# A change to a kernel

A Trainium2 kernel in raw Bass for eight cores. Each change is traced through the code before it is run; then its result is given, and at the end why.

## The inputs

From the reference program:

~~~python
kernel_name = 'mk_recurrent_d1_jaxref_1024_1282f0'
~~~

The reference program's inputs, by name, type and shape, before any split over the cores:

~~~text
L0_attn_hidden: float32 [16, 2048, 1024]
L0_attn_norm1_w: float32 [1024]
L0_attn_norm2_w: float32 [1024]
L0_attn_g_wq: float32 [1024, 1024]
L0_attn_g_kv_down: float32 [1024, 256]
L0_attn_g_k_up: float32 [256, 256]
L0_attn_g_v_up: float32 [256, 256]
L0_attn_g_wo: float32 [1024, 1024]
L0_attn_l_wq: float32 [1024, 1024]
L0_attn_l_wk: float32 [1024, 256]
L0_attn_l_wv: float32 [1024, 256]
L0_attn_l_wo: float32 [1024, 1024]
L0_ffn_W_fc: float32 [4096, 1024]
L0_ffn_b_fc: float32 [4096]
L0_ffn_A_fc: float32 [16, 1024]
L0_ffn_B_fc: float32 [4096, 16]
L0_ffn_W_proj: float32 [1024, 4096]
L0_ffn_b_proj: float32 [1024]
L0_ffn_A_proj: float32 [16, 4096]
L0_ffn_B_proj: float32 [1024, 16]
~~~

## The kernel

This version passes the check below. Parts that the changes do not touch are left out, as marked.

~~~python
import math
import numpy as np
import concourse.bass as bass
import concourse.mybir as mybir
from concourse.bass_utils import run_bass_kernel_spmd
F32 = mybir.dt.float32
F16 = mybir.dt.float16
BF16 = mybir.dt.bfloat16
I32 = mybir.dt.int32
AF = mybir.ActivationFunctionType
ALU = mybir.AluOpType
AXX = mybir.AxisListType.X
D = 1024
LAT = 256
T = 2048
NSEQ = 2
F = 4096
PI = math.pi
TWO_PI = 2.0 * math.pi
EPS_LN = 1e-5
EPS_RMS = 1e-6
BASES = (1000000.0, 10000.0)
MAGIC = 12582912.0
ACT_COMBO_SET = 6
ACT_TRIG_SET = 9
ACT_GELU_SET = 10
ACT_SILU_SET = 18
CALLS = [(0, 0), (1, 0), (0, 1), (1, 1)]
UNITS = [(s, a, sp) for s, a in CALLS for sp in range(4)]
# ... lines 30 to 46 left out
CORES = list(range(-1, 17))
EMPTY = {-1: 64, 16: 24}
STEPS = {c: 8 * len(steps(*UNITS[c][1:])) if 0 <= c < 16 else 0 for c in CORES}
PACE = {c: 3 if STEPS[c] == 24 else 1 for c in CORES}
TICKS = {c: STEPS[c] * PACE[c] or EMPTY[c] for c in CORES}
T0, N0 = {}, {}
_t = _n = 0
for _c in CORES:
    T0[_c], N0[_c] = _t, _n
    _t += TICKS[_c]
    _n += STEPS[_c]
T_END, N_STEPS = _t + 12, _n
STEP, TICK = [], []
for _c in range(16):
    _bl = steps(*UNITS[_c][1:])
    for _p in range(8):
        for _i, (_parts, _tri) in enumerate(_bl):
            TICK.append(T0[_c] + PACE[_c] * (len(STEP) - N0[_c]))
            STEP.append((_c, _p, _parts, _tri, _i == 0, _i == len(_bl) - 1))
STEP_AT = {_t: _n for _n, _t in enumerate(TICK)}
MASKS = [0]
for _s in STEP:
    MASKS.append(MASKS[-1] + (1 if _s[3] else 0))
PAIR_END = [_n for _n, _s in enumerate(STEP) if _s[5]]
def width(n):
    parts = STEP[n][2]
    return min(p[1] for p in parts), max(p[2] for p in parts)
LAG, HOLD = {1: 3, 3: 6}, {1: 4, 3: 7}
V_TICK, VALUES = [], {}
for _n, _s in enumerate(STEP):
    _t = TICK[_n] + LAG[PACE[_s[0]]]
    if _n > 0:
        _t = max(_t, V_TICK[-1] + (HOLD[PACE[_s[0]]] if _s[4] else 0))
    while len(VALUES.get(_t, [])) >= 2:
        _t += 1
    V_TICK.append(_t)
    VALUES.setdefault(_t, []).append(_n)
N_PT = 8
N_Q = 64
QUANT = {7: 10, 8: 5, 9: 6, 10: 7, 11: 6, 12: 7, 13: 6, 14: 6, 15: 11}
CHUNKS = {-1: [(0, _c) for _c in range(8)], 0: [(0, _c) for _c in range(8, 12)],
          1: [(0, _c) for _c in range(12, 16)], 2: [(1, _c) for _c in range(8)],
          3: [(1, _c) for _c in range(8, 16)]}
def piece_cost(kind, u):
    if kind in ("lat", "q", "o"):
        return [512] * 8
    if kind == "kv":
        return [256] * (4 if UNITS[u][1] == 0 else 16)
    if kind == "kt":
        return [128] * 2
    if kind in ("sc1", "sc2"):
        return [128]
    return [128] * 8
def project_pieces(u):
    lat = [("lat", u, lc) for lc in range(2)] if UNITS[u][1] == 0 else []
    tiles = [[("q", u, t, 0), ("q", u, t, 1), ("kv", u, t)] for t in range(4)]
    turns = [[("qt", u, t), ("kt", u, t)] for t in range(4)]
    return lat, tiles, turns
def pieces(c):
    o = [[("o", c - 1, t, 0), ("o", c - 1, t, 1)] for t in range(4)] if c >= 1 else [[], [], [], []]
    z = [[("st", c - 1, t)] for t in range(4)] if c >= 1 and UNITS[c - 1][1] == 0 else [[], [], [], []]
    turn = [[("xt", s, k)] for s, k in CHUNKS.get(c, [])]
    if c + 1 > 15:
        seq = o[0] + o[1] + o[2] + o[3]
    else:
        lat, p, x = project_pieces(c + 1)
        if c == -1:
            return (turn[0] + turn[1] + turn[2] + turn[3] + lat + p[0] + turn[4] + p[1] + x[0] + turn[5] + p[2]
                    + x[1] + turn[6] + p[3] + x[2] + turn[7] + x[3])
        if c == 7:
            seq = (o[0] + o[1] + z[0] + o[2] + z[1] + o[3] + z[2] + lat + p[0] + z[3] + p[1] + x[0] + p[2] + x[1]
                   + p[3] + x[2] + x[3])
        elif c == 8:
            seq = (p[0] + o[0] + o[1] + z[0] + o[2] + z[1] + o[3] + z[2] + p[1] + x[0] + z[3] + p[2] + x[1] + p[3]
                   + x[2] + x[3])
        else:
            seq = (lat + p[0] + o[0] + p[1] + x[0] + z[0] + o[1] + p[2] + x[1] + z[1] + o[2] + p[3] + x[2] + z[2]
                   + o[3] + x[3] + z[3])
    extra, lead, tail = turn, 0, len(seq) // 4 if turn else 0
    if c == 7:
        seq = [("sc1", 0), ("sc1", 1)] + seq[:4] + [("sc2", 0), ("sc2", 1)] + seq[4:]
        extra, lead = [[("lt", j)] for j in range(5)], len(seq) // 3
    if c in QUANT:
        q0 = sum(QUANT[k] for k in QUANT if k < c)
        extra = extra + [[("cor", q0 + i, 0), ("cor", q0 + i, 1)] for i in range(QUANT[c])]
    out, done = [], 0
    for i, pc in enumerate(seq):
        out.append(pc)
        while done < len(extra) and (done + 1) * (len(seq) - lead - tail) <= (i + 1 - lead) * len(extra):
            out += extra[done]
            done += 1
    return out
FOUR = (-1, 0, 4) + tuple(range(8, 17))
SLOT, FIRST, DONE = {}, {}, {}
FILL, LATEST = {}, {}
AFTER_STEPS, AFTER_PIECES = {}, {}
EMIT = {}
X_TICK = {}
for _c in CORES:
    FILL[_c] = pieces(_c)
    _costs = [(pc, piece_cost(pc[0], pc[1])) for pc in FILL[_c]]
    _total = sum(sum(k) for _, k in _costs)
    _room = TICKS[_c] - (5 if TICKS[_c] > 32 else 8)
    _spent, _tick = 0, T0[_c]
    for pc, ks in _costs:
        _bank = min((6, 7, 2, 3) if _c in FOUR else (6, 7), key=lambda b: LATEST[b][1] if b in LATEST else -1)
        _before = LATEST[_bank][0] if _bank in LATEST else None
        SLOT[pc] = (_bank, SLOT[_before][1] + 1 if _before else 0)
        LATEST[_bank] = (pc, len(SLOT))
        if _bank < 4 and _c > 0 and _c - 1 not in FOUR and (_c, _bank) not in AFTER_STEPS.values():
            AFTER_STEPS[pc] = (_c, _bank)
        early = T0[_c]
        if pc[0] in ("qt", "kt"):
            early = DONE[("kv",) + pc[1:]] + 7
        elif pc[0] == "o":
            early = V_TICK[N0[_c] - 1 if _c < 16 else N_STEPS - 1] + 4
        elif pc[0] == "st":
            early = DONE[("o",) + pc[1:] + (1,)] + 3
        elif pc[0] == "xt" and _c == -1:
            early = 7 + 3 * pc[2] + (8 if pc[2] > 3 else 0)
        elif pc[0] == "sc2":
            early = DONE[("sc1", pc[1])] + 3
        elif pc[0] == "lt":
            early = T0[7] + 34
        elif pc[0] == "cor" and pc[2] == 0 and pc[1] > 0:
            early = DONE[("cor", pc[1] - 1, 1)] + 4
        elif pc == ("cor", 0, 0):
            early = T0[7] + 82
        if pc[0] in ("lat", "q") and pc[1] not in X_TICK:
            _u, (_s, _a, _sp) = pc[1], UNITS[pc[1]]
            if _a == 0:
                X_TICK[_u] = max(DONE[("xt", _s, 4 * _sp + 3)] + 3, DONE[("kv", _u - 2, 3)] + 1 if _u > 1 else 0)
            else:
                X_TICK[_u] = T0[_u - 2] + 4
            early = max(early, X_TICK[_u] + 3)
        if _before:
            early = max(early, DONE[_before] + 1)
        for k in ks:
            while _tick < early or (_c >= 0 and _spent > (_tick - T0[_c] + 1) * _total / _room):
                _tick += 1
            FIRST.setdefault(pc, _tick)
            EMIT.setdefault(_tick, []).append(pc)
            _spent += k
        DONE[pc] = _tick
    if _c in FOUR and _c + 1 not in FOUR and _c < 16:
        AFTER_PIECES[N0[_c + 1] + 1 - N0[_c + 1] % 2] = [LATEST[b][0] for b in (2, 3)]
def fbank(pc):
    return SLOT[pc][0]
def fsem(pc):
    return (6, 7, 2, 3).index(SLOT[pc][0])
def fcount(pc):
    return SLOT[pc][1]
def score_pair(n):
    return n % 2 if STEP[n][0] not in FOUR else 0
AGENDA = {e: {} for e in ("DVE", "ACT", "POOL", "SP")}
def at(engine, tick, *item):
    AGENDA[engine].setdefault(tick, []).append(item)
for _P, _e in enumerate(PAIR_END):
    _t = V_TICK[_e]
    at("ACT", _t, "ln", _P)
    at("ACT", _t, "ex", _P)
    at("DVE", _t + 2, "mul", _P)
for _n, _s in enumerate(STEP):
    if _s[3]:
        at("POOL", TICK[_n] + 1, "mask", _n)
_last = -3
for _k in [k for c in sorted(CHUNKS) for k in CHUNKS[c]]:
    _t = max(_last + 3, FIRST[("xt",) + _k] - 7)
    _last = _t
    at("SP", _t if _k[1] > 3 or _k[0] else 0, "x_load", *_k)
    at("DVE", _t + 2, "ln_a", *_k)
    at("ACT", _t + 3, "ln_r", *_k)
    at("DVE", _t + 5, "ln_b", *_k)
    at("ACT", _t + 6, "ln_q", *_k)
    at("SP", _t + 6, "xn_store", *_k)
    assert FIRST[("xt",) + _k] >= _t + 5
W1_TICK = DONE[("xt", 0, 3)] + 1
for _k in range(11):
    at("ACT" if _k < 8 else "DVE", W1_TICK, "w1", _k)
at("DVE", W1_TICK, "table", 0)
for _k in range(2):
    at("ACT", DONE[("q", 0, 0, 1)] + 1, "sines", _k)
at("POOL", T0[0], "wo1")
N_W2 = 16
for _i in range(N_W2):
    _t = T0[3] + 7 * _i
    at("SP", _t, "w2_load", _i)
    at("DVE", _t + 3, "w2", _i)
    at("SP", _t + 4, "w2_store", _i)
_m0, _m1 = T0[4] + 8, T0[7] - 8
for _i in range(64):
    _t = _m0 + (_m1 - _m0) * _i // 64
    at("SP", _t, "mx_load", _i)
    at("DVE", _t + 1, "mx", _i)
N_LORA = 7
for _i in range(N_LORA):
    _t = T0[7] + 8 + 10 * _i
    at("SP", _t, "l_load", _i)
    at("DVE", _t + 5, "l_cast", _i)
at("SP", T0[7], "wq2")
for _i in range(4):
    at("SP", T0[15] + 2 + 8 * _i, "f_load", _i)
at("POOL", DONE[("o", 7, 3, 1)] + 1, "wo2")
for _i in range(N_Q):
    _t = FIRST[("cor", _i, 0)]
    at("SP", max(_t - 11, DONE[("lt", 4)] + 2), "q_load", _i)
    at("ACT", _t - 6, "q_round", _i)
    at("POOL", _t - 5, "q_int", _i, 0)
    at("POOL", _t - 4, "q_int", _i, 1)
    at("SP", DONE[("cor", _i, 1)] + 2, "q_store", _i)
for _u in range(1, 16):
    at("SP", X_TICK[_u], "x_turn", _u)
def by_scalar(pc):
    kind, u = pc[:2]
    if kind == "xt":
        return u == 0 and 4 <= pc[2] < 12
    return kind in ("lat", "cor") or (kind == "q" and u < 2) or (kind in ("kv", "qt", "kt") and u == 0)
for pc in SLOT:
    _d = DONE[pc]
    if by_scalar(pc):
        at("ACT", _d + 1, *pc)
    if pc[0] in ("lat", "cor"):
        pass
    elif pc[0] in ("q", "qt", "kt", "lt", "sc1", "sc2"):
        if not by_scalar(pc):
            at("DVE", _d + 1, *pc)
    elif pc[0] in ("xt", "st"):
        if not by_scalar(pc):
            at("DVE", _d + 1, *pc)
        at("SP", _d + 2, "turn_store", *pc)
    elif pc[0] == "kv":
        if not by_scalar(pc):
            at("DVE", _d + 1, *pc)
        at("DVE", _d + 1, "norm_a", *pc[1:])
        at("ACT", _d + 2, "norm_r", *pc[1:])
        at("DVE", _d + 3, "norm_b", *pc[1:])
        at("DVE", _d + 4, "turn", *pc[1:])
        at("DVE", _d + 5, "rope", *pc[1:])
    elif pc[0] == "o":
        at("DVE", _d + 1, *pc)
        if pc[3] == 0:
            at("SP", max(FIRST[pc] - 6, T0[pc[1]] + 5), "ld", pc[1], pc[2])
        else:
            if UNITS[pc[1]][1] == 0:
                at("ACT", _d + 2, "r2", pc[1], pc[2])
            at("SP", _d + 2, "st", pc[1], pc[2])
URGENT = {"mul": 1, "ln": 1, "ex": 1, "mask": 1, "ln_a": 2}
def agenda(engine, tick):
    return sorted(AGENDA[engine].get(tick, []), key=lambda it: URGENT.get(it[0], 0 if it in SLOT else 3))
class Count:
    def __init__(self, sem):
        self.sem, self.n = sem, 0
    def up(self, ins):
        ins.then_inc(self.sem, 1)
        self.n += 1
def build_program():
    nc = bass.Bass("TRN2", target_bir_lowering=False)
    def inp(name, shape):
        return nc.dram_tensor(name, shape, F32, kind="ExternalInput").ap()
    x = inp("x", [NSEQ, T, D])
    n1w, n2w = inp("norm1_w", [D]), inp("norm2_w", [D])
    g_wq, g_kvd = inp("g_wq", [D, D]), inp("g_kv_down", [D, LAT])
    g_kup, g_vup, g_wo = inp("g_k_up", [LAT, LAT]), inp("g_v_up", [LAT, LAT]), inp("g_wo", [D, D])
    l_wq, l_wk = inp("l_wq", [D, D]), inp("l_wk", [D, LAT])
    l_wv, l_wo = inp("l_wv", [D, LAT]), inp("l_wo", [D, D])
    W_fc, b_fc = inp("W_fc", [F, D]), inp("b_fc", [F])
    A_fc, B_fc = inp("A_fc", [16, D]), inp("B_fc", [F, 16])
    W_pj, b_pj = inp("W_proj", [D, F]), inp("b_proj", [D])
    A_pj, B_pj = inp("A_proj", [16, F]), inp("B_proj", [D, 16])
    out = nc.dram_tensor("out", [NSEQ, T, D], F32, kind="ExternalOutput").ap()
    def scratch(name, shape):
        return nc.dram_tensor(name, shape, BF16, kind="Internal").ap()
    xnd = scratch("xnd", [NSEQ * T, D])
    s1d = scratch("s1d", [NSEQ * T, D])
    sdd = scratch("sdd", [NSEQ * T, D])
    xnT, s1T = scratch("xnT", [32, 128, 1024]), scratch("s1T", [32, 128, 1024])
    wqT = scratch("wqT", [64, 128, 1024])
    w2d = scratch("w2d", [D, 1536])
    NCOL = 106368
    arena = nc.alloc_sbuf_tensor("arena", [128, NCOL], BF16)
    top = [0]
    def take(ncols, dtype=BF16, rows=(0, 128), dims=None):
        off = top[0]
        top[0] = off + ncols
        assert top[0] <= NCOL, top[0]
        ap = arena[rows[0]:rows[1], off:off + ncols]
        if dtype != BF16:
            ap = ap.bitcast(dtype)
        if dims is not None:
            kw = {f"f{i}": d for i, d in enumerate(dims)}
            ap = ap.rearrange(f"p ({' '.join(kw)}) -> p {' '.join(kw)}", **kw)
        return ap
    id_bf, id_f16, id_f32, ones_bf = take(128), take(128, F16), take(256, F32), take(64)
    ones_f32 = take(256, F32, rows=(0, 1))
    epsc, lncol, scl = take(16, F32), take(64, F32), take(16, F32)
    lnst = [take(16, F32) for _ in range(2)]
    P0 = top[0]
    w_off = top[0]
    wkv = take(4096)
    kvd = wkv[:, 0:2048].rearrange("p (k n) -> p k n", k=8)
    kup = wkv[:, 2048:2560].rearrange("p (k n) -> p k n", k=2)
    vup = wkv[:, 2560:3072].rearrange("p (k n) -> p k n", k=2)
    wk2 = wkv[:, 0:2048].rearrange("p (k n) -> p k n", k=8)
# ... lines 350 to 366 left out
    ptb = [take(1024, dims=(2, 512)) for _ in range(N_PT)]
    rec = take(1024, F32)
    qk = [take(1280, F16) for _ in range(2)]
    qkn, qks = take(1280, F16), take(1280, F16)
# ... lines 371 to 422 left out
    ps = nc.alloc_psum_tensor("ps", [128, 4096], F32)
    ps16 = ps[:].bitcast(F16)
    psbf = ps[:].bitcast(BF16)
    def bank(i):
        return ps[:, 512 * i:512 * (i + 1)]
    def sem(name):
        return nc.alloc_semaphore(name=name)
    def sems(name, n):
        return [nc.alloc_semaphore(name=f"{name}{i}") for i in range(n)]
    ones_set, pool_const, dve_const, n12_in = sem("ones_set"), sem("pool_const"), sem("dve_const"), sem("n12_in")
    freq_set, freq_ps, inv_set, tred_set, sin_set = (
        sem("freq_set"), sem("freq_ps"), sem("inv_set"), sems("tred_set", 2), sem("sin_set"))
    dve_seq, act_seq, pool_seq = sem("dve_seq"), sem("act_seq"), sem("pool_seq")
    w1_in, w1_set, kvw_set, wo1_in, wo2_in = sems("w1_in", 3), sem("w1_set"), sem("kvw_set"), sem("wo1_in"), sem("wo2_in")
    w2_in, w2_set, w2_st, wq2_in = sem("w2_in"), sem("w2_set"), sem("w2_st"), sem("wq2_in")
# ... lines 438 to 447 left out
    cos_set = sem("cos_set")
    qk_ps, exp_set, msk_set, pv_ps = sem("qk_ps"), sem("exp_set"), sem("msk_set"), sem("pv_ps")
    rec_set, mul_set = sem("rec_set"), sem("mul_set")
    ld_in, s_st, r2_ss, r2_set = sems("ld_in", 2), sems("s_st", 2), sem("r2_ss"), sem("r2_set")
    fx_in, wfc_in, wpj_in, b_in = sems("fx_in", 2), sems("wfc_in", 4), sems("wpj_in", 2), sem("b_in")
# ... lines 453 to 455 left out
    N_POOL, N_DVE = 5, 5
    N_PAIR = len(PAIR_END)
    def load_table(s, set_id):
        s.add_instruction(mybir.InstLoadActFuncSet(
            name=nc.get_next_instruction_name(), act_func_set_id=set_id, ins=[], outs=[]))
    def tile(u, t):
        s, a, sp = UNITS[u]
        return 4 * u + t, s, 4 * sp + t, 16 * s + 4 * sp + t
    turns = [pc for pc in SLOT if pc[0] in ("xt", "st")]
    def turn_no(pc):
        return turns.index(pc)
    def chunk(m):
        if m in (2, 3):
            return x_more[m - 2], m, 1
        return xb[m % 2], m % 2, (1 if m < 2 else m // 2)
    def normed(m):
        return xt_more[m - 2] if m in (2, 3) else xt[m % 2]
    def turned_in(pc):
        return xnf[0][:, pc[2]] if pc[0] == "xt" and pc[1] == 0 and pc[2] < 4 else tT[turn_no(pc) % 2]
# ... lines 475 to 488 left out
    def w_rows(w, k):
        return w[128 * k:128 * (k + 1), :]
    def quant_tile(w, i):
        if i < 32:
            return w[0][128 * i:128 * (i + 1), :]
        j = i - 32
        return w[1][128 * (j // 4):128 * (j // 4 + 1), 1024 * (j % 4):1024 * (j % 4 + 1)]
    def pe_program(t):
        def free(pc):
            if fcount(pc) > 0:
                t.wait_ge(fl_ev[fsem(pc)], fcount(pc))
            if pc in AFTER_STEPS:
                t.wait_ge(exp_set, N0[AFTER_STEPS[pc][0]])
        def full(pc, i):
            i.then_inc(fl_ps[fsem(pc)], 1)
        def input_in(u):
            if u == 0:
                for k in range(4):
                    pc = ("xt", 0, k)
                    t.wait_ge(fl_ev[fsem(pc)], fcount(pc) + 1)
            else:
                t.wait_ge(xnf_in[u % 2], 16 * ((u + 1) // 2))
        def lat(pc):
            _, u, lc = pc
            if lc == 0:
# ... lines 514 to 517 left out
            for k in range(8):
                i = t.matmul(bank(fbank(pc)), kvd[:, k, 128 * lc:128 * (lc + 1)], xnf[u % 2][:, :, k, :],
                             start=(k == 0), stop=(k == 7))
                if k == 7:
                    full(pc, i)
                yield
        def query(pc):
# ... lines 525 to 532 left out
            for k in range(8):
                i = t.matmul(bank(fbank(pc)), xnf[u % 2][:, tci, k, :],
                             wq[:, k, 512 * half:512 * (half + 1)], start=(k == 0), stop=(k == 7))
                if k == 7:
                    full(pc, i)
                yield
        def keyval(pc):
            _, u, tci = pc
            cols = slice(128 * tci, 128 * (tci + 1))
            free(pc)
            b = bank(fbank(pc))
            if UNITS[u][1] == 0:
                for lc in range(2):
                    t.wait_ge(fl_ev[fsem(("lat", u, lc))], fcount(("lat", u, lc)) + 1)
                for j, w in enumerate((kup, vup)):
                    for lc in range(2):
# ... lines 549 to 575 left out
        def project_out(pc):
            _, u, tci, half = pc
            if tci == 0 and half == 0:
                t.wait_ge(mul_set, 8 * (u + 1))
                if u == 0:
                    t.wait_ge(wo1_in, 16 * 4)
# ... lines 582 to 584 left out
            for k in range(8):
                i = t.matmul(bank(fbank(pc)), attn_m[u % 2][:, k, 128 * tci:128 * (tci + 1)],
                             wo[:, k, 512 * half:512 * (half + 1)], start=(k == 0), stop=(k == 7))
                if k == 7:
                    full(pc, i)
                yield
        def lora_turn(pc):
            j = pc[1]
            c0 = 1024 * fbank(pc)
            t.wait_ge(l_set, 1 if j < 4 else 2)
            free(pc)
            for k in range(8):
                i = t.transpose(psbf[0:16, c0 + 128 * k:c0 + 128 * (k + 1)],
                                lstg[:, 16 * (8 * j + k):16 * (8 * j + k + 1)], id_bf)
                if k == 7:
                    full(pc, i)
                yield
        def scale(pc):
            kind, wi = pc
            b = bank(fbank(pc))
            if kind == "sc1":
                t.wait_ge(mx_set, 32 * (wi + 1))
# ... lines 607 to 614 left out
        def correct(pc):
# ... lines 616 to 623 left out
            free(pc)
            b = bank(fbank(pc))
            for j in range(4):
                k = 4 * half + j
# ... lines 628 to 643 left out
        def turn_rows(pc):
# ... lines 645 to 654 left out
            for k in range(8):
# ... lines 656 to 658 left out
                yield
        kinds = {"lat": lat, "q": query, "kv": keyval, "qt": turned, "kt": turned, "o": project_out,
                 "lt": lora_turn, "sc1": scale, "sc2": scale, "cor": correct,
                 "xt": turn_rows, "st": turn_rows}
        def spare(c):
            for pc in FILL[c]:
                for _ in kinds[pc[0]](pc):
                    yield
        def scores(n):
            u, p, parts, tri, first, last = STEP[n]
            if n == N0[u]:
                last = {}
                for pc in [(kind, u, tci) for tci in range(4) for kind in ("kv", "qt", "kt")]:
                    last[fsem(pc)] = max(last.get(fsem(pc), 0), fcount(pc) + 1)
                for b in last:
# ... lines 674 to 679 left out
            for kc, s0, s1, q0 in parts:
                for h in range(2):
                    i = t.matmul(bank(2 * score_pair(n) + h)[:, s0:s1],
                                 k1f[u // 4 % 2][64 * h:64 * h + 64, p // 4, 128 * kc:128 * (kc + 1)],
                                 q1f[u % 2][64 * h:64 * h + 64, p, q0:q0 + s1 - s0], start=True, stop=True)
            i.then_inc(qk_ps, 1)
        def values(n):
# ... lines 687 to 691 left out
            if first and 8 * u + p > 0:
                t.wait_ge(mul_set, 8 * u + p)
            for j, (kc, s0, s1, q0) in enumerate(parts):
                for h in range(2):
                    t.matmul(bank(4)[64 * h:64 * h + 64, q0:q0 + s1 - s0],
                             vb[u // 4 % 2][:, kc, p // 4, 64 * h:64 * h + 64], ptb[n % N_PT][:, h, s0:s1],
                             start=(first and j == 0), stop=(last and j == len(parts) - 1))
# ... lines 699 to 702 left out
            for j, (s0, s1, q0) in enumerate(sums):
                for h in range(2):
                    i = t.matmul(bank(5)[64 * h:64 * h + 64, q0:q0 + s1 - s0], ones_bf, ptb[n % N_PT][:, h, s0:s1],
                                 start=(first and j == 0), stop=(last and j == len(sums) - 1))
            i.then_inc(pv_ps, 1)
        t.wait_ge(freq_set, 2)
        t.wait_ge(dve_const, N_DVE)
        t.matmul(bank(0)[:, 0:64], ones_f32, frow[0:1, 32:96], start=True, stop=True).then_inc(freq_ps, 1)
        t.wait_ge(pool_const, N_POOL)
        for c in CORES:
            work = spare(c)
            for tick in range(T0[c], T0[c] + TICKS[c]):
                for m in VALUES.get(tick, []):
                    values(m)
                if tick in STEP_AT:
                    scores(STEP_AT[tick])
                for _ in EMIT.get(tick, []):
                    next(work)
            for _ in work:
                raise AssertionError("work left over")
        for sp in range(8):
            t.wait_ge(fx_in[sp % 2], 16 * (sp // 2 + 1))
            for fk in range(32):
                n = 32 * sp + fk
                if sp == 0 and fk % 8 == 0:
                    t.wait_ge(wfc_in[fk // 8], 16)
                if sp == 0 and fk == 0:
                    t.wait_ge(mul_set, N_PAIR)
                    for b in LATEST:
                        t.wait_ge(fl_ev[fsem(LATEST[b][0])], fcount(LATEST[b][0]) + 1)
                if n >= 4:
                    t.wait_ge(gl_set, n - 3)
                for k in range(8):
                    i = t.matmul(bank(fk % 4), wfcT[:, fk, k, :], fx[sp % 2][:, :, k, :],
                                 start=(k == 0), stop=(k == 7))
                i.then_inc(fc_ps, 1)
            for tci in range(4):
                for half in range(2):
                    n = 8 * sp + 2 * tci + half
                    if n >= 4:
                        t.wait_ge(pj_ev, n - 3)
                    for fk in range(32):
                        if sp == 0 and tci == 0 and fk == 0:
                            t.wait_ge(wpj_in[half], 16)
                        if tci == 0 and half == 0 and (fk == 0 or fk >= 28):
                            t.wait_ge(gl_set, 32 * sp + max(fk + 1, 28))
                        i = t.matmul(bank(4 + n % 4), h2[:, fk, 128 * tci:128 * (tci + 1)],
                                     wpjT[:, 4 * half:4 * half + 4, fk // 8, fk % 8, :], start=(fk == 0), stop=(fk == 31))
                    i.then_inc(pj_ps, 1)
    def act_program(s_):
        seq = Count(act_seq)
        def rsqrt(src, tmp, dst, n, eps, done):
            seq.up(s_.activation(tmp, src, AF.Ln, scale=1.0 / n, bias=eps))
            s_.wait_ge(act_seq, seq.n)
            s_.activation(dst, tmp, AF.Exp, scale=-0.5).then_inc(done, 1)
        def exponent(n):
            q0, q1 = width(n)
            j = score_pair(n)
            s_.wait_ge(qk_ps, n + 1)
            if n >= N_PT:
                s_.wait_ge(pv_ps, n - N_PT + 1)
            s_.activation(ptb[n % N_PT][:, :, q0:q1],
                          ps[:, 1024 * j:1024 * (j + 1)].rearrange("p (h q) -> p h q", h=2)[:, :, q0:q1],
                          AF.Exp, scale=0.125).then_inc(exp_set, 1)
        def item(kind, *arg):
            if kind == "ln":
                P = arg[0]
                s_.wait_ge(pv_ps, PAIR_END[P] + 1)
                if P > 0:
                    s_.wait_ge(mul_set, P)
                seq.up(s_.activation(rec, bank(5), AF.Ln))
            elif kind == "ex":
                s_.wait_ge(act_seq, seq.n)
                s_.activation(rec, rec, AF.Exp, scale=-1.0).then_inc(rec_set, 1)
            elif kind == "lat":
                u, lc = arg
                pc = ("lat", u, lc)
                b = fsem(pc)
                s_.wait_ge(fl_ps[b], fcount(pc) + 1)
                if lc == 0 and u > 0:
                    last = ("kv", u - 1, 3)
                    s_.wait_ge(fl_ps[fsem(last)], fcount(last) + 1)
                s_.activation(latf[:, lc, :], bank(fbank(pc)), AF.Copy).then_inc(fl_ev[b], 1)
            elif kind in ("q", "kv"):
                n, s, c, m = tile(arg[0], arg[1])
                pc = (kind,) + arg
                b = fsem(pc)
                src = bank(fbank(pc))
                rcol = r1b[:, m:m + 1]
                s_.wait_ge(fl_ps[b], fcount(pc) + 1)
                s_.wait_ge(r1_set, m + 1)
                if kind == "q":
                    if n >= 2:
                        s_.wait_ge(nrm_set, n - 1)
                    s_.activation(qk[n % 2][:, 512 * arg[2]:512 * (arg[2] + 1)], src, AF.Copy,
                                  scale=rcol).then_inc(fl_ev[b], 1)
                else:
                    if arg[1] == 0:
                        for j in range(2):
                            s_.wait_ge(xn_st[j], 32)
                    s_.activation(qk[n % 2][:, 1024:1280], src[:, 0:256], AF.Copy, scale=rcol)
                    s_.activation(vb[0][:, c], src[:, 256:512].rearrange("p (a x) -> p a x", a=2), AF.Copy,
                                  scale=rcol).then_inc(fl_ev[b], 1)
            elif kind == "xt":
                pc = (kind,) + arg
                b = fsem(pc)
                c0 = 1024 * fbank(pc)
                j = turn_no(pc)
                s_.wait_ge(fl_ps[b], fcount(pc) + 1)
                if j >= 6:
                    s_.wait_ge(tT_st[j % 2], 16 * (j // 2))
                s_.activation(turned_in(pc), psbf[:, c0:c0 + 1024].rearrange("p (k q) -> p k q", k=8),
                              AF.Copy).then_inc(fl_ev[b], 1)
            elif kind in ("qt", "kt"):
                u, t_ = arg
                pc = (kind, u, t_)
                b = fsem(pc)
                c0 = 1024 * fbank(pc)
                s_.wait_ge(fl_ps[b], fcount(pc) + 1)
                if kind == "qt":
                    s_.activation(q1f[0][:, :, 128 * t_:128 * (t_ + 1)],
                                  ps16[:, c0:c0 + 1024].rearrange("p (a q) -> p a q", a=8), AF.Copy).then_inc(fl_ev[b], 1)
                else:
                    s_.activation(k1f[0][:, :, 128 * t_:128 * (t_ + 1)],
                                  ps16[:, c0:c0 + 256].rearrange("p (a q) -> p a q", a=2), AF.Copy).then_inc(fl_ev[b], 1)
            elif kind == "norm_r":
                n = 4 * arg[0] + arg[1]
                s_.wait_ge(ss_set, n + 1)
                if n >= 2:
                    s_.wait_ge(nrm_set, n - 1)
                rsqrt(lnc[n % 2][:, 0:20], lnc[n % 2][:, 0:20], lnr[n % 2], 64, epsc[:, 1:2], rs_set)
# ... lines 834 to 847 left out
            elif kind == "w1":
# ... lines 849 to 855 left out
                for a in range(2):
                    for b in range(2):
                        i = s_.activation(dst6[:, a, :, b], src6[:, a, b].transpose([0, 1, 3, 2]), AF.Copy,
                                          scale=n12[:, k:k + 1])
                i.then_inc(w1_set, 1)
            elif kind == "sines":
                b, = arg
                if b == 0:
                    load_table(s_, ACT_TRIG_SET)
                s_.wait_ge(tred_set[b], 1)
                sines, cosines = [red.rearrange("p (a i) -> p a i", a=16) for red in tabs[b][3]]
                s_.activation(tab[b][1][:, :, 0, :], sines, AF.Sin, scale=-1.0)
                s_.activation(tab[b][1][:, :, 1, :], sines, AF.Sin).then_inc(sin_set, 1)
                s_.wait_ge(tred_set[b], 2)
                s_.activation(tab[b][0], cosines, AF.Sin).then_inc(sin_set, 1)
                if b == 1:
                    load_table(s_, ACT_COMBO_SET)
            elif kind == "q_round":
# ... lines 874 to 876 left out
                if i == 0:
                    s_.wait_ge(scl_set, 2)
                s_.activation(qwi[i % 2], qwi[i % 2], AF.Identity, scale=scl[:, 2 * wi + 1:2 * wi + 2],
                              bias=epsc[:, 2:3]).then_inc(qy_set, 1)
            elif kind == "cor":
# ... lines 882 to 886 left out
                if half == 0 and i >= 2:
                    s_.wait_ge(qw_st[i % 2], 16 * (i // 2))
                s_.activation(qw_o[i % 2][:, 512 * half:512 * (half + 1)], bank(fbank(pc)), AF.Copy,
                              scale=scl[:, 2 * wi:2 * wi + 1]).then_inc(fl_ev[b], 1)
            else:
                raise AssertionError(kind)
# ... lines 893 to 895 left out
        for b in range(2):
            s_.activation(frow[0:1, 32 * (b + 1):32 * (b + 2)], frow[0:1, 0:32], AF.Exp,
                          scale=-math.log(BASES[b]) / 32.0).then_inc(freq_set, 1)
        s_.wait_ge(x_in[1], 16)
        for j in range(2):
# ... lines 901 to 917 left out
        last = ("o", 15, 3, 1)
        s_.wait_ge(mul_set, N_PAIR)
        s_.wait_ge(fl_ps[fsem(last)], fcount(last) + 1)
        for sp in range(8):
            load_table(s_, ACT_GELU_SET)
            for fk in range(32):
                n = 32 * sp + fk
                s_.wait_ge(fc_ps, n + 1)
                if fk == 0 and sp > 0:
                    s_.wait_ge(pj_ps, 8 * sp)
                s_.activation(h2[:, fk, :], bank(fk % 4), AF.Gelu, bias=bfc[:, fk:fk + 1]).then_inc(gl_set, 1)
            load_table(s_, ACT_SILU_SET)
            for tci in range(4):
# ... lines 931 to 933 left out
    def dve_program(v):
        seq = Count(dve_seq)
        def follow(ins):
            seq.up(ins)
            v.wait_ge(dve_seq, seq.n)
        def rope_angles():
            v.wait_ge(inv_set, 1)
            v.wait_ge(pool_const, N_POOL)
            angles(v, 0, follow)
        squares = []
        def squares_free(sem_, value):
            if squares:
                v.wait_ge(*squares.pop())
            squares.append((sem_, value))
        def permuted(dst, src, col):
            src6 = src.rearrange("p (a b c d e) -> p a b c d e", a=2, b=2, c=4, d=32, e=2)
            dst6 = dst.rearrange("p (a c b e d) -> p a c b e d", a=2, c=4, b=2, e=2, d=32)
            for a in range(2):
                for b in range(2):
                    i = v.tensor_scalar(dst6[:, a, :, b], src6[:, a, b].transpose([0, 1, 3, 2]), col, None, ALU.mult)
            return i
        def halves(ap):
            return ap.rearrange("p (h i two) -> p h two i", two=2, i=32)
        def heads(ap):
            return ap.rearrange("p (h two i) -> p h two i", two=2, i=32)
# ... lines 959 to 963 left out
                    i = v.tensor_scalar(kvd[:, j, :], st_d[:, j, :], n12[:, j:j + 1], None, ALU.mult)
                i.then_inc(kvw_set, 1)
            elif k == 9:
                for j in range(2):
                    i = v.tensor_copy(kup[:, j, :].rearrange("p (h two i) -> p h two i", two=2, i=32),
                                      halves(st_k[:, j, :]))
                i.then_inc(kvw_set, 1)
            else:
                v.tensor_copy(vup, st_v).then_inc(kvw_set, 1)
        def w2(i):
            k = i % 8
            v.wait_ge(w2_in, 16 * (i + 1) if i < 8 else 16 * (8 + 2 * (i - 7)))
            if i > 0:
                v.wait_ge(w2_st, 16 * i)
            col = n12[:, 8 + k:9 + k]
            if i < 8:
                permuted(wst, wtmp, col).then_inc(w2_set, 1)
            else:
                v.tensor_scalar(wst[:, 0:256].rearrange("p (h two i) -> p h two i", two=2, i=32),
                                halves(wtmp[:, 0:256]), col, None, ALU.mult)
                v.tensor_scalar(wst[:, 256:512], wtmp[:, 256:512], col, None, ALU.mult).then_inc(w2_set, 1)
        def maximum(i):
            b, wi = i % 2, i // 32
            v.wait_ge(mx_in[b], 16 * (i // 2 + 1))
            v.tensor_reduce(lncol[:, 20 + b:21 + b], mxb[b], AXX, ALU.max,
                            apply_absolute_value=True).then_inc(mx_free, 1)
            v.wait_ge(mx_free, i + 1)
            mx = lncol[:, 16 + wi:17 + wi]
            if i % 32 == 0:
                v.tensor_copy(mx, lncol[:, 20 + b:21 + b]).then_inc(mx_set, 1)
            else:
                v.wait_ge(mx_set, i)
                v.tensor_tensor(mx, mx, lncol[:, 20 + b:21 + b], ALU.max).then_inc(mx_set, 1)
        def l_cast(i):
            v.wait_ge(l_in, 16 * (i + 1))
            if i == 0:
                v.wait_ge(w2_st, 16 * N_W2)
                v.tensor_copy(lstg[:, 0:512], ltmp[:, 0:512]).then_inc(l_set, 1)
            elif i == 1:
                v.tensor_copy(lstg[:, 512:640], ltmp[:, 0:128]).then_inc(l_set, 1)
            elif i == 2:
                v.wait_ge(scl_set, 2)
                v.tensor_scalar(a_fc, ltmp[0:16, :], scl[0:16, 1:2], 2.0, ALU.mult, ALU.mult).then_inc(l_set, 1)
            else:
                v.tensor_scalar(a_pj[:, 1024 * (i - 3):1024 * (i - 2)], ltmp[32:48, :], scl[32:48, 3:4], 2.0,
                                ALU.mult, ALU.mult).then_inc(l_set, 1)
        def item(kind, *arg):
            pc = (kind,) + arg
            if pc in SLOT:
                b = fsem(pc)
                v.wait_ge(fl_ps[b], fcount(pc) + 1)
                src = bank(fbank(pc))
                c0 = 1024 * fbank(pc)
            if kind == "mul":
                P = arg[0]
                u, pr = P // 8, P % 8
                v.wait_ge(rec_set, P + 1)
                if u >= 2 and pr == 0:
                    old = ("o", u - 2, 3, 1)
                    v.wait_ge(fl_ps[fsem(old)], fcount(old) + 1)
                v.tensor_tensor(attn_m[u % 2][:, pr, :], bank(4), rec, ALU.mult).then_inc(mul_set, 1)
            elif kind in ("q", "kv"):
                n, s, c, m = tile(arg[0], arg[1])
                a = UNITS[arg[0]][1]
                rcol = (r1b if a == 0 else r2b)[:, m:m + 1]
                if kind == "kv" and arg[0] == 1:
                    v.wait_ge(r1_set, m + 1)
                if kind == "q":
                    if arg[2] == 0:
                        v.wait_ge(r1_set if a == 0 else r2_set, m + 1)
                    v.tensor_scalar(qk[n % 2][:, 512 * arg[2]:512 * (arg[2] + 1)], src, rcol, None,
                                    ALU.mult).then_inc(fl_ev[b], 1)
                else:
                    u = arg[0]
                    v.tensor_scalar(qk[n % 2][:, 1024:1280], src[:, 0:256], rcol, None, ALU.mult)
                    if u >= 8 and u % 4 == 0 and arg[1] == 0:
                        v.wait_ge(pv_ps, N0[u - 4])
                    v.tensor_scalar(vb[u // 4 % 2][:, c], src[:, 256:512].rearrange("p (a x) -> p a x", a=2), rcol,
                                    None, ALU.mult).then_inc(fl_ev[b], 1)
            elif kind == "norm_a":
                n = 4 * arg[0] + arg[1]
                kv = ("kv",) + arg
                v.wait_ge(fl_ev[fsem(kv)], fcount(kv) + 1)
                for half in range(2):
                    q = ("q",) + arg + (half,)
                    if by_scalar(q):
                        v.wait_ge(fl_ev[fsem(q)], fcount(q) + 1)
                squares_free(ss_set, n + 1)
                follow(v.tensor_tensor(sqj[:, 0:1280], qk[n % 2], qk[n % 2], ALU.mult))
                v.tensor_reduce(lnc[n % 2][:, 0:20], sqj[:, 0:1280].rearrange("p (h i) -> p h i", i=64), AXX,
                                ALU.add).then_inc(ss_set, 1)
            elif kind == "norm_b":
                n, s, c, m = tile(*arg)
                a = UNITS[arg[0]][1]
                v.wait_ge(rs_set, n + 1)
                if n > 0:
                    v.wait_ge(trn_set, n)
                    v.wait_ge(cos_set, n)
                v.tensor_tensor(qkn.rearrange("p (h i) -> p h i", i=64), qk[n % 2].rearrange("p (h i) -> p h i", i=64),
                                lnr[n % 2].unsqueeze(2).broadcast_to([128, 20, 64]), ALU.mult).then_inc(nrm_set, 1)
            elif kind == "turn":
                n, s, c, m = tile(*arg)
                a = UNITS[arg[0]][1]
                v.wait_ge(nrm_set, n + 1)
                if n > 0:
                    v.wait_ge(rope_set, n)
                else:
                    v.wait_ge(sin_set, 4)
                src2 = qkn.rearrange("p (h two i) -> p h two i", two=2, i=32)
                dst2 = qks.rearrange("p (h two i) -> p h two i", two=2, i=32)
                for x_ in range(2):
                    sinb = tab[a][1][:, c, x_, :].unsqueeze(1).broadcast_to([128, 20, 32])
                    i = v.tensor_tensor(dst2[:, :, x_, :], src2[:, :, 1 - x_, :], sinb, ALU.mult)
# ... lines 1077 to 1101 left out
            elif kind == "o":
# ... lines 1103 to 1114 left out
                if half == 1 and UNITS[u][1] == 0:
# ... lines 1116 to 1119 left out
                    v.scalar_tensor_tensor(sqj[:, 0:1024], s1b[n % 2], 1.0, s1b[n % 2], ALU.bypass, ALU.mult,
                                           accum_out=lncol[:, 6 + m % 2:7 + m % 2]).then_inc(r2_ss, 1)
            elif kind == "ln_a":
                m = 16 * arg[0] + arg[1]
                st = lnst[m % 2]
# ... lines 1125 to 1185 left out
        v.wait_ge(freq_ps, 1)
        v.tensor_copy(invb, bank(0)[:, 0:64]).then_inc(inv_set, 1)
        for tick in range(T_END):
            for it in agenda("DVE", tick):
                item(*it)
        v.wait_ge(b_in, 32)
# ... lines 1192 to 1194 left out
        for n in range(32):
# ... lines 1196 to 1198 left out
            for half in range(2):
                m = 2 * n + half
                cols = slice(512 * half, 512 * (half + 1))
                v.wait_ge(pj_ps, m + 1)
                v.scalar_tensor_tensor(gbuf[b][:, cols], bank(4 + m % 4), 1.0, bpj[:, cols], ALU.bypass,
                                       ALU.add).then_inc(pj_ev, 1)
            v.wait_ge(si_set, n + 1)
# ... lines 1206 to 1210 left out
    def pool_program(p):
        def wo_load(w, done):
            for gp in range(2):
                for h in range(2):
                    r0 = 512 * gp + 256 * h
                    p.dma_start(out=wo[64 * h:64 * h + 64, 4 * gp:4 * gp + 4, :],
                                in_=w[r0:r0 + 256, :].rearrange("(k r) n -> r k n", k=4)).then_inc(done, 16)
        def item(kind, *arg):
            if kind == "mask":
                n = arg[0]
                tri = STEP[n][3]
                p.wait_ge(exp_set, n + 1)
                for j, (which, col) in enumerate(tri):
                    ap = ptb[n % N_PT][:, :, col:col + 128]
                    if which == "c":
                        i = p.affine_select(out=ap, in_=ap, pattern=[[0, 2], [1, 128]], compare_op=ALU.is_ge, fill=0.0,
                                            base=0, channel_multiplier=-1)
                    else:
                        i = p.affine_select(out=ap, in_=ap, pattern=[[0, 2], [-1, 128]], compare_op=ALU.is_ge,
                                            fill=0.0, base=-1, channel_multiplier=1)
                i.then_inc(msk_set, 1)
            elif kind == "q_int":
                i, half = arg
                p.wait_ge(qy_set, i + 1)
                if i > 1:
                    old = ("cor", i - 2, half)
                    p.wait_ge(fl_ps[fsem(old)], fcount(old) + 1)
                cols = slice(512 * half, 512 * (half + 1))
                p.tensor_scalar(qw_i[i % 2][:, cols], qwi[i % 2][:, cols], MAGIC, None, ALU.subtract).then_inc(qi_set, 1)
            elif kind == "wo1":
                p.wait_ge(sin_set, 4)
                p.wait_ge(xn_set, 4)
                wo_load(g_wo, wo1_in)
            elif kind == "wo2":
                old = ("o", 7, 3, 1)
                p.wait_ge(fl_ps[fsem(old)], fcount(old) + 1)
                wo_load(l_wo, wo2_in)
            else:
                raise AssertionError(kind)
# ... lines 1250 to 1260 left out
        p.wait_ge(inv_set, 1)
        seq = Count(pool_seq)
        def follow(ins):
            seq.up(ins)
            p.wait_ge(pool_seq, seq.n)
        angles(p, 1, follow)
        for tick in range(T_END):
            for it in agenda("POOL", tick):
                item(*it)
        for n in range(34):
            if n < 32:
                b = n % 2
                s, c = n // 16, n % 16
                if n == 0:
                    for st in range(2):
                        p.wait_ge(s_st[st], 16 * 32)
                        p.wait_ge(qw_st[st], 16 * 32)
                    p.wait_ge(mul_set, N_PAIR)
                if n >= 2:
                    p.wait_ge(y_set, n - 1)
# ... lines 1281 to 1288 left out
    def sp_program(q):
        def fx_load(sp):
            if sp >= 2:
                q.wait_ge(fc_ps, 32 * (sp - 1))
            q.dma_start(out=fx[sp % 2].rearrange("p t k q -> p t (k q)"),
                        in_=xnT[4 * sp:4 * sp + 4].rearrange("t p n -> p t n")).then_inc(fx_in[sp % 2], 16)
        def wfc_load(j):
            q.dma_start(out=wfcT[:, 8 * j:8 * j + 8].rearrange("p t k q -> p t (k q)"),
                        in_=wqT[8 * j:8 * j + 8].rearrange("t p n -> p t n")).then_inc(wfc_in[j], 16)
        def item(kind, *arg):
# ... lines 1299 to 1323 left out
            elif kind == "x_turn":
# ... lines 1325 to 1333 left out
                if u >= 2:
                    last = ("kv", u - 2, 3)
                    q.wait_ge(fl_ps[fsem(last)], fcount(last) + 1)
                q.dma_start(out=xnf[u % 2].rearrange("p t k q -> p t (k q)"),
# ... lines 1338 to 1370 left out
            elif kind == "wq2":
                last = ("kv", 7, 3)
                q.wait_ge(fl_ps[fsem(last)], fcount(last) + 1)
                q.wait_ge(w2_st, 16 * N_W2)
# ... lines 1375 to 1417 left out
            elif kind == "f_load":
                j = arg[0]
                last = ("kv", 15, 3)
                q.wait_ge(fl_ps[fsem(last)], fcount(last) + 1)
                if j < 2:
# ... lines 1423 to 1425 left out
                elif j == 2:
                    q.wait_ge(pv_ps, N0[12])
                    fx_load(0)
                else:
# ... lines 1430 to 1437 left out
        for b in range(2):
            q.wait_ge(s_st[b], 16 * 32)
            q.wait_ge(qw_st[b], 16 * 32)
        q.wait_ge(mul_set, N_PAIR)
        last = ("o", 15, 3, 1)
        q.wait_ge(fl_ps[fsem(last)], fcount(last) + 1)
# ... lines 1444 to 1457 left out
_INPUT_MAP = [
# ... lines 1459 to 1483 left out
~~~

## The check

Each version is built for the chip and then run in the instruction-level simulator with its race detector on. The run must end, and the outputs must be finite and agree with the reference within bounds. A version can fail by a data race, a semaphore race, a deadlock, NaN or inf, wrong values, a read of memory that it has not written, or a refusal by the build. The simulator fills memory that was never written with NaN and refuses most reads of bytes that still belong to an earlier tile. The race detector takes semaphore waits and drains, with what follows from them, as order. Queue order serves between TensorE's matmuls and transposes, except in the row-tile case below; on another engine it does not order a compute instruction's write after an earlier compute instruction's read, whatever the distance. It also counts as data races, when nothing orders them, two engines on one PSUM bank and 32-partition quadrant, reads included; two matmuls from different row tiles of one tiling mode into one bank and quadrant; and two Pool instructions in which different Q7 cores both read or both write the same 16 partitions, the cores being counted from each operand's start partition. A wait on an engine's compute instruction covers its earlier compute instructions. Most reads of SBUF or PSUM bytes last written under another tensor's name are refused, padding included.

## Change 1, to the kernel above

~~~diff
--- before.py
+++ after.py
@@ -111,8 +111,8 @@
     else:
         lat, p, x = project_pieces(c + 1)
         if c == -1:
-            return (turn[0] + turn[1] + turn[2] + turn[3] + lat + p[0] + turn[4] + p[1] + x[0] + turn[5] + p[2]
-                    + x[1] + turn[6] + p[3] + x[2] + turn[7] + x[3])
+            return (turn[0] + turn[1] + turn[2] + turn[3] + lat + p[0] + p[1] + turn[4] + x[0] + p[2] + turn[5] + x[1]
+                    + p[3] + turn[6] + x[2] + turn[7] + x[3])
         if c == 7:
             seq = (o[0] + o[1] + z[0] + o[2] + z[1] + o[3] + z[2] + lat + p[0] + z[3] + p[1] + x[0] + p[2] + x[1]
                    + p[3] + x[2] + x[3])
@@ -164,6 +164,8 @@
             early = DONE[("o",) + pc[1:] + (1,)] + 3
         elif pc[0] == "xt" and _c == -1:
             early = 7 + 3 * pc[2] + (8 if pc[2] > 3 else 0)
+        elif pc[0] == "kv" and _c == -1 and pc[2] > 0:
+            early = DONE[("kv", 0, pc[2] - 1)] + 2
         elif pc[0] == "sc2":
             early = DONE[("sc1", pc[1])] + 3
         elif pc[0] == "lt":
@@ -203,9 +205,7 @@
     AGENDA[engine].setdefault(tick, []).append(item)
 for _P, _e in enumerate(PAIR_END):
     _t = V_TICK[_e]
-    at("ACT", _t, "ln", _P)
-    at("ACT", _t, "ex", _P)
-    at("DVE", _t + 2, "mul", _P)
+    at("DVE", _t + 1, "mul", _P)
 for _n, _s in enumerate(STEP):
     if _s[3]:
         at("POOL", TICK[_n] + 1, "mask", _n)
@@ -225,7 +225,7 @@
     at("ACT" if _k < 8 else "DVE", W1_TICK, "w1", _k)
 at("DVE", W1_TICK, "table", 0)
 for _k in range(2):
-    at("ACT", DONE[("q", 0, 0, 1)] + 1, "sines", _k)
+    at("ACT", DONE[("kv", 0, 0)] + 3, "sines", _k)
 at("POOL", T0[0], "wo1")
 N_W2 = 16
 for _i in range(N_W2):
@@ -290,7 +290,7 @@
             if UNITS[pc[1]][1] == 0:
                 at("ACT", _d + 2, "r2", pc[1], pc[2])
             at("SP", _d + 2, "st", pc[1], pc[2])
-URGENT = {"mul": 1, "ln": 1, "ex": 1, "mask": 1, "ln_a": 2}
+URGENT = {"mul": 1, "mask": 1, "ln_a": 2}
 def agenda(engine, tick):
     return sorted(AGENDA[engine].get(tick, []), key=lambda it: URGENT.get(it[0], 0 if it in SLOT else 3))
 class Count:
@@ -765,16 +765,7 @@
                           ps[:, 1024 * j:1024 * (j + 1)].rearrange("p (h q) -> p h q", h=2)[:, :, q0:q1],
                           AF.Exp, scale=0.125).then_inc(exp_set, 1)
         def item(kind, *arg):
-            if kind == "ln":
-                P = arg[0]
-                s_.wait_ge(pv_ps, PAIR_END[P] + 1)
-                if P > 0:
-                    s_.wait_ge(mul_set, P)
-                seq.up(s_.activation(rec, bank(5), AF.Ln))
-            elif kind == "ex":
-                s_.wait_ge(act_seq, seq.n)
-                s_.activation(rec, rec, AF.Exp, scale=-1.0).then_inc(rec_set, 1)
-            elif kind == "lat":
+            if kind == "lat":
                 u, lc = arg
                 pc = ("lat", u, lc)
                 b = fsem(pc)
@@ -1017,6 +1008,10 @@
             if kind == "mul":
                 P = arg[0]
                 u, pr = P // 8, P % 8
+                v.wait_ge(pv_ps, PAIR_END[P] + 1)
+                if P > 0:
+                    v.wait_ge(mul_set, P)
+                v.reciprocal(rec, bank(5)).then_inc(rec_set, 1)
                 v.wait_ge(rec_set, P + 1)
                 if u >= 2 and pr == 0:
                     old = ("o", u - 2, 3, 1)
~~~

### Trace

1. Hunks in order.
 - `pieces(-1)`: `p[1]` moves ahead of `turn[4]`, and later turns shift. This touches banks 6, 7, 2, 3, `fl_ps`/`fl_ev`, `SLOT` and `DONE`.
 - A new `early` of `DONE[("kv", 0, t-1)] + 2` applies to `kv` in c = -1.
 - The `ln` and `ex` entries leave the ACT agenda, and `mul` moves from `_t + 2` to `_t + 1` on DVE.
 - `sines` moves from `DONE[q 0,0,1] + 1` to `DONE[kv 0,0] + 3` (ACT tables, `sin_set`).
 - `URGENT` loses two keys.
 - The ACT branches that wrote `rec` by Ln and Exp go, along with their waits on `pv_ps`, `mul_set` and `act_seq`.
 - DVE `mul` gains waits on `pv_ps` and `mul_set`, and a `reciprocal(rec, bank(5))` that raises `rec_set`.

2. New ticks for c = -1, where only `early` moves `_tick`:
 - xt0 to xt3 are at 7, 10, 13, 16 in banks 6, 7, 2, 3.
 - `X_TICK[0]` = 16 + 3 = 19, so lat0 and lat1 are at 22 (banks 6, 7), and q00 and q01 at 22 (banks 2, 3).
 - kv0 at 23 (bank 6), q10 and q11 at 23 (banks 7, 2), kv1 at max(23, 25) = 25 (bank 3), xt4 at 27 (bank 6).
 - qt0 and kt0 at 30 (banks 7, 2), q20 and q21 at 30 (banks 3, 6), kv2 at 31 (bank 7), xt5 at 31 (bank 2).
 - qt1 and kt1 at 32 (banks 3, 6), q30 and q31 at 32 (banks 7, 2), kv3 at 33 (bank 3), xt6 at 33 (bank 6).
 - qt2 and kt2 at 38 (banks 7, 2), xt7 at 38 (bank 3), qt3 and kt3 at 40 (banks 6, 7).
 The last tick is 40 of 64, so `work left over` cannot rise. Each bank's next piece comes at least one tick after its last.

3. Does the chunk assertion `FIRST[xt] >= _t + 5` still hold? Chunk starts are 0, 3, 6, 9, then max(12, 20) = 20, max(23, 24) = 24, max(27, 26) = 27 and max(30, 31) = 31. Firsts 27, 31, 33, 38 exceed them by 7, 7, 6, 7. For xt6, `ln_b` is at 32 and `ln_q` at 33. If PE needs `ln_q`, ACT at 33 first evacuates tick-32 pieces and then runs `ln_q`, ahead of `norm_r` by insertion. No cycle forms.

4. Could ACT block on `s_.wait_ge(nrm_set, n - 1)` before the norm it needs? Tiles 0 and 1 skip it. q20 is evacuated at 31 and needs `nrm_set` 1, from `norm_b` 0 at tick 26. q30 at 33 needs 2, from `norm_b` 1 at 28. `norm_r` runs at 25, 27, 33, 35; its tiles 2 and 3 need the same counts. All are earlier. The `kv` write into `qk` follows its tile's `q` wait on ACT.

5. Is DVE order still right with tiles two ticks apart?
 - Tile 0: `norm_a` 24, `norm_b` 26, `turn` 27, `rope` 28. Tile 1: 26, 28, 29, 30.
 - At 26, `norm_b` 0 was inserted before `norm_a` 1; the latter waits for kv1's ACT evacuation, a SLOT item first in ACT tick 26.
 - At 28, `rope` 0 precedes `norm_b` 1, because SLOT holds kv0 first and `sorted` is stable. `norm_b` 1 waits `trn_set` 1 and `cos_set` 1, and `turn` 1 waits `rope_set` 1.
 - Tiles 2 and 3 tie the same way at 34 and 36.
 The spacing of 2 is enough. The lines that raise `trn_set` and `cos_set` are left out; no printed POOL or ACT item raises them.

6. Memory on that path: `lnc`, `lnr` and `qk` have two copies. `norm_a` 2 at 32 overwrites `lnc[0]` after `norm_b` 0 waited on `rs_set` 1, which covers the ACT read. `sqj` is guarded by `squares_free` in program order. `qkn` is guarded by the two waits above.

7. `sines` at ACT tick 26: can `turn` 0 (DVE 27, `sin_set` 4) deadlock with it? Ahead of it on ACT come `norm_r` 0 (25, needing `norm_a` 0 at 24), kv1's evacuation (PE 25) and `ln_q` 4 (needing `ln_b` 4 at 25). All are before DVE tick 27. `tred_set` comes from angle work started at DVE tick 17 and on POOL. That is acyclic as printed.

8. Table state: both `sines` entries are adjacent in tick 26, the first loads `ACT_TRIG_SET` and the second ends with `ACT_COMBO_SET`. `norm_r` 0 at 25 and `norm_r` 1 and `ln_r` 5 at 27 lie outside. The Trainium skill's ScalarE page says a function missing from the active set yields garbage silently; here no Ln or Exp falls between the loads.

9. The old `sines` preceded `norm_r` 0, so `norm_b` 0 was also ordered behind the sine reads; now it is not. Is anything overwritten meanwhile? `wo_load` waits `sin_set` 4 explicitly, and so does `turn` 0. The layout of `tabs` is left out, so an alias with `sqj` or `qkn` cannot be settled; `qkn` itself is a fresh `take`.

10. DVE normalisation, P = 0: `pv_ps` reaches `PAIR_END[0] + 1`, `reciprocal` reads bank 5 into `rec`, `rec_set` 1 is waited for, then bank 4 times `rec`. P = 1 waits `mul_set` 1 before rewriting `rec`, closing write-after-read on the same engine. The last P waits `N_PAIR - 1` in the same way. `rec_set` has one incrementing engine among printed lines.

11. PE against bank 5: `values` of the next pair begins with `t.wait_ge(mul_set, 8 * u + p)` before touching banks 4 and 5. That `mul` waited on its reciprocal, so both reads are done. The final projections into banks 4 to 7 wait `mul_set` at `N_PAIR`. No new bank conflict arises.

12. Operands: `rec` is 1024 bf16 columns, that is 512 fp32; bank 5 is 128 x 512 fp32. `reciprocal` has one PSUM input and `tensor_tensor` still has one (bank 4). The Trainium skill's PSUM page limits VectorE to one PSUM tensor input, which both satisfy. The values equal exp(-ln x).

13. Does `mul` at V_TICK + 1 block DVE ahead of something PE needs? PE at V_TICK runs `values` first, so it needs pieces only from earlier ticks, whose evacuations fall at V_TICK or sooner. Scores run at least 3 ticks earlier, masks one tick after them, and printed ACT items wait on DVE work of earlier ticks. The exponent placement on ACT is left out. HOLD of 4 leaves the next pair after the `mul`. `T_END` covers the last one.

14. Waits removed from ACT: did they order other ACT writes? `exponent` has its own `qk_ps` and `pv_ps` waits, `lat` waits on `kv`, `q` on `nrm_set`, `cor` on `qw_st`, and GELU waits `mul_set` at `N_PAIR`. `act_seq` still counts consistently inside `rsqrt`. None printed leaned on the removed ones.

15. Later calls: xt7 at 38 gives `x_turn` for u = 1 at 41, after its `turn_store` at 40. xt order, hence `tT` parity, is unchanged; xt6 waits `tT_st[0]` at 48, from stores of turns 0, 2, 4.

16. The riskiest new access is DVE's rewrite of `rec` and its read of bank 5, closed by `v.wait_ge(mul_set, P)` and by PE's `mul_set` wait. The residual doubt is unseen aliasing around the later `sines`. No fault is found on the printed lines, so the forecast is that the check passes.

Verdict before the run: it passes the check (chance of passing: 82 in 100).

### Result

The version passed the check.

## Why change 1 passed

A near version deadlocked:

~~~text
DeadlockException: Deadlock detected!
simulate(): machine quiescent with 5 timeline(s) still parked — deadlock:
  Core 0: DVE waits for an instruction of its own.
  Core 0: DVE is stuck at I-22427 (EventSemaphore, just before kernel.py:1055): trn_set (Sem165) is 0 and must be >= 1. DVE I-22433 (TensorTensor, kernel.py:1069) would add 1, but comes 6 instructions after this wait, on the same engine; 63 more instructions would add to it.
[cut]
~~~

From that version to this one:

~~~diff
--- before.py
+++ after.py
@@ -165,4 +165,6 @@
         elif pc[0] == "xt" and _c == -1:
             early = 7 + 3 * pc[2] + (8 if pc[2] > 3 else 0)
+        elif pc[0] == "kv" and _c == -1 and pc[2] > 0:
+            early = DONE[("kv", 0, pc[2] - 1)] + 2
         elif pc[0] == "sc2":
             early = DONE[("sc1", pc[1])] + 3
~~~

The change puts `p[1]` directly after `p[0]`, so tiles 0 and 1 come close together on DVE. `norm_b` of tile 1 waits `v.wait_ge(trn_set, n)` with n = 1, and `turn` of tile 0 must stand before it on the same engine.

Without the `early` line, kv0 and kv1 both finish at tick 23. Both `norm_b` items then land at DVE tick 26, and `turn` of tile 0 only at 27. The run shows this: I-22427 waits `trn_set` >= 1, and I-22433, six instructions later on DVE, would add it. The printed code gives the same count: the `cos_set` wait, tile 1's multiply, the `nrm_set` and `sin_set` waits, then two `turn` multiplies. The second is therefore the incrementing one.

`early = DONE[("kv", 0, pc[2] - 1)] + 2` moves kv1 to 25. `turn` 0 is at 27, `rope` 0 and `norm_b` 1 at 28, with `rope` first because `sorted` is stable and kv0 precedes kv1 in `SLOT`.

The deciding rule comes from the message: DVE "waits for an instruction of its own". The skill's TensorE page agrees that DVE is strict FIFO. On the reciprocal path `v.wait_ge(mul_set, P)` orders the rewrite of `rec` after its last read, `v.wait_ge(rec_set, P + 1)` orders its next read after the write, and PE's own `mul_set` wait guards bank 5.

On a chip. No chip run of this version is shown, and a pass in the simulator leaves that open.

The trace in hindsight. The forecast was right. Step 5 decided it: kv1 at 25 puts `norm_b` 1 at 28, behind `turn` 0 at 27 and `rope` 0. The recounted ticks of steps 2 and 3 hold.



Step 5 left open who raises `trn_set`; the message names a DVE TensorTensor, the second multiply of `turn`. It does not name the raiser of `cos_set`.

Step 9 rested on the unseen layout of `tabs`, and step 13 on the unseen placement of `exponent`. The simulator pass closes both for this checker only.

To carry over. When a static agenda moves pieces closer together, list each engine's items tick by tick with the tie order, and check that every wait on a same-engine semaphore comes after the instruction that raises it.
